# A change to a kernel

A Trainium2 kernel in raw Bass. Each change is traced through the code before it is run; then its result is given, and at the end why.

## The inputs

From the reference program:

~~~python
kernel_name = 'mk_perceiver_d1_seqx_r8_638a38'
~~~

The reference program's inputs, by name, type and shape:

~~~text
x: float32 [128, 32, 256]
ctx_1024: float32 [128, 257, 128]
L0_xattn_Wq: float32 [256, 2048]
L0_xattn_Wk: float32 [128, 2048]
L0_xattn_Wv: float32 [128, 2048]
L0_xattn_Wo: float32 [2048, 256]
L0_xattn_gq: float32 [128]
L0_xattn_gk: float32 [128]
L0_attn_mu_x: float32 [256]
L0_attn_Wx1: float32 [256, 160]
L0_attn_Wx2: float32 [5, 32, 256]
L0_attn_Wr: float32 [256, 128]
L0_attn_Ww1: float32 [256, 64]
L0_attn_Ww2: float32 [64, 128]
L0_attn_bw: float32 [128]
L0_attn_Wk: float32 [256, 128]
L0_attn_Wv: float32 [256, 256]
L0_attn_Wg: float32 [256, 256]
L0_attn_bonus: float32 [32, 4]
L0_attn_gn_w: float32 [8]
L0_attn_gn_b: float32 [8]
L0_attn_Wo: float32 [256, 256]
L0_ffn_w_gate: float32 [1024, 256]
L0_ffn_w_up: float32 [1024, 256]
L0_ffn_w_down: float32 [256, 1024]
~~~

## The kernel

This version passes the check below. Parts that the changes do not touch are left out, as marked.

~~~python
from contextlib import ExitStack
import concourse.bass as bass
from concourse import mybir
F32=mybir.dt.float32; F32R=mybir.dt.float32r; BF16=mybir.dt.bfloat16; I32=mybir.dt.int32
ACT=mybir.ActivationFunctionType; ALU=mybir.AluOpType; AX=mybir.AxisListType
P=128
def new_semaphore(nc, held, name):
    held.append(nc.alloc_semaphore(name))
    return held[-1]
def ge(eng, sem, val):
    if isinstance(val, int) and val <= 0: return
    eng.wait_ge(sem, val)
def wait_apart(eng, mark, const, *waits):
    for sem, val in waits:
# ... lines 15 to 19 left out
def make_identity(eng, ident, sem):
    eng.memset(ident[:, :], 0.0).then_inc(sem, 1)
# ... lines 22 to 28 stand in the diff
    GROUPS = B // 4
    HALF = 4 * P
    CH = N // 2
    with ExitStack() as st:
        sb = lambda n, s, d: st.enter_context(nc.sbuf_tensor(n, s, d))
# ... lines 34 to 40 stand in the diff
        ct_hi = [sb(f"kn_ct_hi{i}", [P, HALF], F32R) for i in range(2)]
        ct_lo = [sb(f"kn_ct_lo{i}", [P, HALF], F32R) for i in range(2)]
        sq = [sb(f"kn_sq{i}", [P, CH], F32) for i in range(2)]
        ssq = [sb(f"kn_ssq{i}", [P, 8 * H], F32) for i in range(2)]
        ms = sb("kn_ms", [P, 8 * H], F32)
        rk = [sb(f"kn_rk{i}", [P, 8 * H], F32) for i in range(2)]
# ... lines 47 to 60 left out
        keys_ready, sq_ready, ssq_ready = sem("keys_ready"), sem("sq_ready"), sem("ssq_ready")
# ... lines 62 to 68 stand in the diff
            sp.dma_start(wk[:, :], wk_dram).then_inc(wk_loaded, 16)
# ... lines 70 to 75 left out
            def store_rk(i, s):
                g = 2 * i + s
                sp.wait_ge(rkt_copied, g + 1)
                for half in range(2):
                    dst = rk_dram[bass.ds(4 * g, 4), :, half * P:(half + 1) * P].rearrange("b h s -> (b h) s")
                    sp.dma_start(dst, rkT[s][4 * half * H:4 * (half + 1) * H, :]).then_inc(rkt_stored[s], 16)
# ... lines 82 to 87 stand in the diff
                    store_rk(i, s)
# ... lines 89 to 92 left out
            sp.wait_ge(step_ready, 4 * GROUPS + 4)
# ... lines 94 to 99 stand in the diff
        def _(pe):
# ... lines 101 to 276 left out
PER = 8
def query_norms(nc, held, x_dram, wq_hi, wq_lo, xT_dram, rq_dram):
    B, SQ, DIM = x_dram.shape
    N = wq_hi.shape[2]
    H = N // P
    PARTS = N // 512
    TILES = B * SQ // P
    x_tok = x_dram.rearrange("b q d -> (b q) d")
    with ExitStack() as st:
        def sb(n, s, d=F32): return st.enter_context(nc.sbuf_tensor("qn_" + n, s, d))
        def pb(n): return st.enter_context(nc.psum_tensor("qn_" + n, [P, 512], F32))
# ... lines 288 to 295 stand in the diff
        qss = [sb(f"qss{n}", [P, H]) for n in range(2)]
        ms = sb("ms", [P, H])
        rq = sb("rq", [P, TILES, H])
# ... lines 299 to 304 left out
        stats_ready, mv_ready, norm_ready, xln_ready = sem("stats_ready"), sem("mv_ready"), sem("norm_ready"), sem("xln_ready")
# ... lines 306 to 334 left out
            def queries(t, c):
                m = PARTS * t + c
                ge(pe, qsq_ready, m - 3)
                r = slice(c * 512, (c + 1) * 512)
                for a in range(2):
                    hi, lo = xT_hi[t % 2][:, a, :], xT_lo[t % 2][:, a, :]
                    pe.matmul(b_q[m % 4][:, :], hi, wq_hi[:, a, r], start=(a == 0), stop=False)
                    pe.matmul(b_q[m % 4][:, :], hi, wq_lo[:, a, r], start=False, stop=False)
                    mm = pe.matmul(b_q[m % 4][:, :], lo, wq_hi[:, a, r], start=False, stop=(a == 1))
                mm.then_inc(q_ready, 1)
# ... lines 345 to 354 left out
        def _(act):
            def normalise(t):
# ... lines 357 to 363 stand in the diff
                ge(act, q_ready, PARTS * (t - 1))
# ... lines 365 to 382 left out
        def _(dve):
            def statistics(t):
                n = t % 2
# ... lines 386 to 393 stand in the diff
                ge(dve, q_ready, PARTS * (t - 1))
# ... lines 395 to 397 left out
            def sums(t, c):
# ... lines 399 to 401 left out
                dve.wait_ge(qsq_ready, m + 1)
# ... lines 403 to 426 stand in the diff
                pool.wait_ge(norm_ready, 3 * t + 2)
                pool.tensor_scalar(shift[n][:, :], mv[n][:, 0:1], rstd[n][:, 0:1], -1.0, ALU.mult, ALU.mult).then_inc(norm_ready, 1)
            def inverse_root(t):
                pool.wait_ge(qss_ready, PARTS * (t + 1))
                ge(pool, rq_ready, 2 * t)
# ... lines 432 to 452 stand in the diff
    QUADS = B // 4
    W = SKV + 1
    SCALE = float(P) ** -0.5
    x_tok = x_dram.rearrange("b q d -> (b q) d")
    x1_tok = x1_dram.rearrange("b q d -> (b q) d")
    with ExitStack() as st:
# ... lines 459 to 477 stand in the diff
# ... lines 478 to 481 left out
# ... lines 482 to 500 stand in the diff
                        if last != "k":
                            pe.wait_ge(act_done, by("act", n - 8))
# ... lines 503 to 510 stand in the diff
                            mm = pe.transpose(b[:, u * P:(u + 1) * P], wq[:, a, h * P:(h + 1) * P], ident[:, :])
# ... lines 512 to 525 left out
# ... lines 526 to 532 stand in the diff
                    mm.then_inc(filled, 1)
            @block.scalar
            def _(act):
                for n, (kind, k) in enumerate(STEPS):
# ... lines 537 to 546 left out
                    if kind == "vo":
                        out = vo_hi[:, 2 * k:2 * k + 2, :].rearrange("p h i -> p (h i)")
# ... lines 549 to 555 stand in the diff
                for n, (kind, k) in enumerate(STEPS):
# ... lines 557 to 572 left out
        xT = [sb(f"xT{n}", [P, 2, 2, TOK], F32R) for n in range(2)]
        rq_rows = [sb(f"rq_rows{n}", [P, 2, 4, 4], F32) for n in range(2)]
        u_hi, u_lo = sb("u_hi", [P, PER, 4, 4 * SQ], F32R), sb("u_lo", [P, PER, 4, 4 * SQ], F32R)
        rows = [sb(f"rows{n}", [P, 2, C], F32) for n in range(4)]
# ... lines 577 to 595 stand in the diff
# ... lines 596 to 598 left out
        rk_loaded, xT_loaded, rq_loaded, ps_stored, ps_loaded, xres_loaded, x1_stored = \
# ... lines 600 to 605 stand in the diff
# ... lines 606 to 611 left out
        def live(b, n=B):
            return not isinstance(b, int) or 0 <= b < n
        def run(engine, slot):
# ... lines 615 to 618 left out
# ... lines 619 to 625 stand in the diff
        def pairs_ahead(b, bb):
            if isinstance(b, int) and not 0 <= b < B - PER:
                return ()
            n = bb % PER
            return (n - 1, n) if n == PER - 1 else (n - 1,) if n else ()
# ... lines 631 to 636 stand in the diff
# ... lines 637 to 643 left out
        def _(sp):
# ... lines 645 to 658 left out
            def load_rq(i, n):
                ge(sp, sc_used, 4 * PER * (i - 1))
                sp.dma_start(rq_rows[n][:, :, :, :].rearrange("p t g b -> p (t g b)"),
                             rq_dram[bass.ds(i, 1), :, :].rearrange("i p n -> p (i n)")).then_inc(rq_loaded[n], 16)
            def store_stray(Q, n):
# ... lines 664 to 671 stand in the diff
                    sp.dma_start(vs_rows[n][w * 64:(w + 1) * 64, 0, :].bitcast(F32),
                                 vs_dram[0, bass.ds(4 * Q, 4), :, :].rearrange("b h d -> (b h) d")).then_inc(ps_loaded[n], 16)
# ... lines 674 to 679 left out
            def slot(b, bb, r):
                if live(b + 2):
# ... lines 682 to 688 stand in the diff
                    if live(i + 2, SBS):
                        load_x(i + 2, bb // PER)
                if bb % 4 == 2 and live(quad(bb, r) - 1, QUADS):
# ... lines 692 to 694 left out
                    ge(sp, x1_ready, Q - 1)
# ... lines 696 to 703 stand in the diff
# ... lines 704 to 720 left out
        def _(pe):
# ... lines 722 to 726 left out
            def queries(bank, n, x, odd):
                for k in range(2):
                    h = 2 * n + k
                    for a in range(2):
                        mm = triple(bank[:, k * TOK:(k + 1) * TOK], (qk_hi[:, a, h, :], qk_lo[:, a, h, :]),
# ... lines 732 to 782 stand in the diff
                if part == 0:
                    pe.wait_ge(olo_ready, 4 * Q + 4)
# ... lines 785 to 787 left out
                if part == 3:
                    pe.wait_ge(ps_loaded[n], 16 * 11 * uses)
# ... lines 790 to 816 stand in the diff
# ... lines 817 to 821 left out
            for k in range(H // 2):
                ge(pe, vslo_ready, k - 1)
                for v in range(2):
                    mm = triple(b_p[k % 2][:, v * DIM:(v + 1) * DIM], (stray_hi[:, :], stray_lo[:, :]), (vo_hi[:, 2 * k + v, :], vo_lo[:, 2 * k + v, :]))
# ... lines 826 to 831 stand in the diff
            def queries(bank, odd, n, done):
                act.wait_ge(u_ready, done)
                act.activation(u_pair(u_hi, odd, n), bank[:, :].rearrange("p (h b q) -> p h b q", h=2, b=PER), ACT.Copy).then_inc(uhi_ready, 1)
# ... lines 835 to 864 stand in the diff
                    if c == 0:
# ... lines 866 to 873 stand in the diff
                queries(b_u0[n % 4], 0, n, n + 1)
# ... lines 875 to 883 left out
        def _(dve):
            def queries(bank, odd, n, done):
                dve.wait_ge(uhi_ready, done)
                dve.tensor_tensor(u_pair(u_lo, odd, n), bank[:, :].rearrange("p (h b q) -> p h b q", h=2, b=PER), u_pair(u_hi, odd, n).bitcast(F32),
                                  ALU.subtract).then_inc(ulo_ready, 1)
            def ctx_lo(b, bb):
# ... lines 890 to 906 stand in the diff
                c, q = bb % 4, bb // 4 % 2
                dve.wait_ge(ohi_ready, b + 1)
                if c == 0:
                    ge(dve, out_ready, quad(bb, r) - 1)
                w = slice(c * SQ, (c + 1) * SQ)
# ... lines 912 to 919 stand in the diff
                        dve.wait_ge(out_ready, Q + 1)
# ... lines 921 to 952 stand in the diff
# ... lines 953 to 967 left out
        def _(pool):
# ... lines 969 to 975 left out
            def last_key(b, bb):
                n = bb % 2
                wait_apart(pool, cell(12 + n), const, (sc_ready, 4 * b - 4))
                for w, s in ((cT_hi, stray_hi), (cT_lo, stray_lo)):
# ... lines 980 to 988 stand in the diff
# ... lines 989 to 994 left out
def time_mixing(nc, held, x1_dram, mu_dram, wx1_dram, wx2_dram, wr_dram, ww1_dram, ww2_dram, bw_dram, wk_dram, wv_dram,
                wg_dram, bonus_dram, gw_dram, gb_dram, wo_dram, x2_dram):
    B, SQ, DIM = x1_dram.shape
    NMIX, RLO = wx2_dram.shape[0:2]
    NH, HQK = bonus_dram.shape
    DK, DV, GLO = wr_dram.shape[1], wv_dram.shape[1], ww1_dram.shape[1]
    HV = gw_dram.shape[0]
    ST = HQK * HV
    T = 4
    GROUPS = SQ // T
    TOK = T * B
    ORDER = [1, 0, 2, 3, 4]
    with ExitStack() as st:
        def sb(n, s, d=F32): return st.enter_context(nc.sbuf_tensor("tm_" + n, s, d))
        def pb(n, w=512): return st.enter_context(nc.psum_tensor("tm_" + n, [P, w], F32))
        def sem(n): return new_semaphore(nc, held, "tm_" + n)
        ident = sb("ident", [P, P])
        wx1 = sb("wx1", [P, 2, NMIX * RLO])
        wx2, wx2l = sb("wx2", [P, DIM]), sb("wx2l", [RLO, DIM])
        wr, wk, wv, wg = sb("wr", [P, 2, DK]), sb("wk", [P, 2, DK]), sb("wv", [P, 2, DV]), sb("wg", [P, 2, DV])
        ww1, ww2 = sb("ww1", [P, 2, GLO]), sb("ww2", [GLO + 1, DK])
        wo = sb("wo", [P, 2, DIM])
# ... lines 1017 to 1022 left out
        total, nmean, ssq, rstd, shiftn = (sb(w, [P, T]) for w in ("total", "nmean", "ssq", "rstd", "shiftn"))
        varx = sb("varx", [P, T])
        xT = [sb(f"xT{n}", [P, 2, B + TOK]) for n in range(2)]
# ... lines 1026 to 1030 left out
        rk = [sb(f"rk{n}", [P, T, 2 * DK]) for n in range(2)]
# ... lines 1032 to 1045 left out
        S = pb("S", ST * NH)
# ... lines 1047 to 1049 left out
        sum_ready, nmean_ready, ssq_ready, norm_ready, xn_ready = (sem(n) for n in ("sum_ready", "nmean_ready", "ssq_ready", "norm_ready", "xn_ready"))
# ... lines 1051 to 1062 left out
        def live(j):
            return 0 <= j < GROUPS
# ... lines 1065 to 1195 left out
            def statistics(j):
                n = j % 2
                act.wait_ge(xg_loaded[n], 16 * (j // 2 + 1))
                ge(act, nmean_ready, j)
                for t in range(T):
                    s = act.activation(junk[:, t, :], xg[n][:, t, :], ACT.Copy, accum_out=total[:, t:t + 1])
                s.then_inc(sum_ready, 1)
                act.wait_ge(nmean_ready, j + 1)
                ge(act, norm_ready, 3 * j)
                for t in range(T):
                    s = act.activation(junk[:, t, :], xg[n][:, t, :], ACT.Square, bias=nmean[:, t:t + 1], accum_out=ssq[:, t:t + 1])
                s.then_inc(ssq_ready, 1)
# ... lines 1208 to 1485 left out
    B, SQ, DIM = x2_dram.shape
# ... lines 1487 to 1489 left out
    TILES = SQ
    with ExitStack() as st:
        def sb(n, s, d=F32, stack=st): return stack.enter_context(nc.sbuf_tensor("ff_" + n, s, d))
        def pb(n, w=512, stack=st): return stack.enter_context(nc.psum_tensor("ff_" + n, [P, w], F32))
        def sem(n): return new_semaphore(nc, held, "ff_" + n)
        ident, identb = sb("ident", [P, P]), sb("identb", [P, P], BF16)
# ... lines 1496 to 1579 left out
        stats, mv, rstd = [sb(f"stats{n}", [P, 6]) for n in range(4)], [sb(f"mv{n}", [P, 2]) for n in range(4)], [sb(f"rstd{n}", [P, 2]) for n in range(4)]
        hT = sb("hT", [P, DIM])
        amax, top, inv, s, cg, cu = ([sb(f"{w}{n}", [P, 1]) for n in range(4)] for w in ("amax", "top", "inv", "s", "cg", "cu"))
# ... lines 1583 to 1590 left out
        b_x, b_y, b_g, b_u = pb("b_x"), pb("b_y"), pb("b_g"), pb("b_u")
# ... lines 1592 to 1596 left out
        stats_ready, mv_ready, rstd_ready = sem("stats_ready"), sem("mv_ready"), sem("rstd_ready")
# ... lines 1598 to 1608 left out
        def live(t):
            return not isinstance(t, int) or 0 <= t < TILES
# ... lines 1611 to 1768 left out
            def statistics(t, n):
                dve.wait_ge(x_loaded[n % 4], 16 * ((t - n % 4) // 4 + 1) if isinstance(t, int) else 4 * (t - n % 4) + 16)
                dve.bn_stats(stats[n % 4][:, :], x[n % 4][:, :]).then_inc(stats_ready, 1)
                wait_apart(dve, cell(n % 4), None, (stats_ready, t + 1), (rstd_ready, 2 * (t - 3)))
                dve.bn_aggr(mv[n % 4][:, :], stats[n % 4][:, :]).then_inc(mv_ready, 1)
# ... lines 1774 to 1840 left out
            def inverse_std(t, n):
                wait_apart(pool, cell(4 + n % 4), const, (mv_ready, t + 1), (quant, QN * (t - 4) + 4))
                pool.tensor_scalar(rstd[n % 4][:, 0:1], mv[n % 4][:, 1:2], EPS, None, ALU.add).then_inc(rstd_ready, 1)
                pool.wait_ge(rstd_ready, 2 * t + 1)
                pool.tensor_tensor(rstd[n % 4][:, 1:2], rstd[n % 4][:, 0:1], mhalf[:, :], ALU.pow).then_inc(rstd_ready, 1)
# ... lines 1846 to 1854 left out
def perceiver_layer(nc, x, ctx, wq, wk, wv, wo, gq, gk, mu, wx1, wx2, wr, ww1, ww2, bw, twk, twv, twg, bonus, gn_w, gn_b, two,
                    w_gate, w_up, w_down, hadamard, out):
    B, SQ, DIM = x.shape
    heads = wk.shape[1] // P
    rk = nc.dram_tensor("key_norms", [B, heads, (ctx.shape[1] + 3) // 4 * 4], F32).ap()
    x1 = nc.dram_tensor("x_after_attention", [B, SQ, DIM], F32).ap()
    x2 = nc.dram_tensor("x_after_mixing", [B, SQ, DIM], F32).ap()
    xT = nc.dram_tensor("normed_columns", [B // PER, P, 2, 2, PER * SQ // P, P], F32).ap()
    rq = nc.dram_tensor("query_norms", [B // PER, P, PER * heads // 4], F32).ap()
# ... lines 1864 to 1875 stand in the diff
    held = []
# ... lines 1877 to 1882 left out
def kernel(**inputs):
# ... lines 1884 to 1891 left out
    rows = _np.arange(128)
    shared = rows[:, None] & rows[None, :]
    odd = sum((shared >> bit) & 1 for bit in range(7)) & 1
    arrays["in_hadamard_dram"] = _np.where(odd, -1.0, 1.0).astype(_np.float32)
    for name, a in arrays.items():
        args.append(nc.dram_tensor(name, a.shape, _mybir.dt.from_np(a.dtype), kind="ExternalInput").ap())
# ... lines 1898 to 1901 left out
~~~

## The check

Each version is built for the chip and then run in the instruction-level simulator with its race detector on. The run must end, and the outputs must be finite and agree with the reference within bounds. A version can fail by a data race, a semaphore race, a deadlock, NaN or inf, wrong values, a read of memory that it has not written, or a refusal by the build. The simulator fills memory that was never written with NaN and refuses most reads of bytes that still belong to an earlier tile. The race detector takes semaphore waits and drains, with what follows from them, as order. Queue order serves between TensorE's matmuls and transposes, except in the row-tile case below; on another engine it does not order a compute instruction's write after an earlier compute instruction's read, whatever the distance. It also counts as data races, when nothing orders them, two engines on one PSUM bank and 32-partition quadrant, reads included; two matmuls from different row tiles of one tiling mode into one bank and quadrant; and two Pool instructions in which different Q7 cores both read or both write the same 16 partitions, the cores being counted from each operand's start partition. A wait on an engine's compute instruction covers its earlier compute instructions. Most reads of SBUF or PSUM bytes last written under another tensor's name are refused, padding included.

## Change 1, to the kernel above

~~~diff
--- before.py
+++ after.py
@@ -22,7 +22,7 @@
     eng.wait_ge(sem, 1)
     eng.affine_select(out=ident[:, :], in_=ident[:, :], compare_op=ALU.not_equal, fill=1.0,
                       base=0, pattern=[[-1, P]], channel_multiplier=1).then_inc(sem, 1)
-def key_norms(nc, held, ctx_dram, wk_dram, rk_dram, wq_dram, wq, wq_hi, wq_lo):
+def key_norms(nc, held, ctx_dram, wk_dram, rk_dram, wq_dram, wv_dram, wo_dram, wq, wk, wv, wo, wq_hi, wq_lo):
     B, SKV, C = ctx_dram.shape
     N = wk_dram.shape[1]
     H = N // P
@@ -34,7 +34,6 @@
         pb = lambda n, s, d: st.enter_context(nc.psum_tensor(n, s, d))
         sem = lambda n: new_semaphore(nc, held, n)
         ident = sb("kn_ident", [P, P], F32)
-        wk = sb("kn_wk", [P, N], F32)
         wk_hi = sb("kn_wk_hi", [P, N], F32R)
         wk_lo = sb("kn_wk_lo", [P, N], F32R)
         rows = [sb(f"kn_rows{i}", [P, 8, C], F32) for i in range(2)]
@@ -62,7 +61,7 @@
         ms_ready, rkt_ready, rkt_copied = sem("ms_ready"), sem("rkt_ready"), sem("rkt_copied")
         rkt_stored = [sem(f"rkt_stored{i}") for i in range(2)]
         stray_stored = sem("stray_stored")
-        wq_loaded, wq_split = sem("wq_loaded"), sem("wq_split")
+        wq_loaded, wq_split, wvo_loaded = sem("wq_loaded"), sem("wq_split"), sem("wvo_loaded")
         block = st.enter_context(nc.Block())
         @block.sync
         def _(sp):
@@ -82,6 +81,8 @@
             load_rows(0, 0)
             load_rows(0, 1)
             sp.dma_start(wq[:, :, :], wq_dram.rearrange("(a p) n -> p a n", p=P)).then_inc(wq_loaded, 16)
+            sp.dma_start(wv[:, :], wv_dram).then_inc(wvo_loaded, 16)
+            sp.dma_start(wo[:, :, :], wo_dram.rearrange("(h p) n -> p h n", p=P)).then_inc(wvo_loaded, 16)
             with sp.Fori(0, GROUPS // 2 - 1) as i:
                 for s in range(2):
                     load_rows(i + 1, s)
@@ -94,6 +95,7 @@
             sp.dma_start(rk_dram[:, :, 2 * P:2 * P + 1], rk[0][0:B, 0:H].rearrange("p (h o) -> p h o", o=1),
                          allow_slow_non_contiguous=True).then_inc(stray_stored, 16)
             sp.wait_ge(stray_stored, 16)
+            sp.wait_ge(wvo_loaded, 32)
             for s in range(2):
                 sp.wait_ge(rkt_stored[s], 16 * 2 * (GROUPS // 2))
         @block.tensor
@@ -288,8 +290,8 @@
         def sem(n): return new_semaphore(nc, held, "qn_" + n)
         ident, mhalf = sb("ident", [P, P]), sb("mhalf", [P, H])
         x = [sb(f"x{n}", [P, DIM]) for n in range(4)]
-        stats, mv = [sb(f"stats{n}", [P, 6]) for n in range(2)], [sb(f"mv{n}", [P, 2]) for n in range(2)]
-        varx, rstd, shift = ([sb(f"{w}{n}", [P, 1]) for n in range(2)] for w in ("varx", "rstd", "shift"))
+        stats, mv = [sb(f"stats{n}", [P, 6]) for n in range(2)], [sb(f"mv{n}", [P, 2]) for n in range(4)]
+        varx, rstd, shift = ([sb(f"{w}{n}", [P, 1]) for n in range(4)] for w in ("varx", "rstd", "shift"))
         xln = [sb(f"xln{n}", [P, DIM]) for n in range(2)]
         xT_hi, xT_lo = ([sb(f"xT_{w}{n}", [P, 2, P], F32R) for n in range(2)] for w in ("hi", "lo"))
         qsq = [sb(f"qsq{n}", [P, 512]) for n in range(4)]
@@ -357,7 +359,7 @@
                 n = t % 2
                 act.wait_ge(norm_ready, 3 * (t + 1))
                 ge(act, x_turned, t - 1)
-                act.activation(xln[n][:, :], x[t % 4][:, :], ACT.Identity, bias=shift[n][:, 0:1], scale=rstd[n][:, 0:1]).then_inc(xln_ready, 1)
+                act.activation(xln[n][:, :], x[t % 4][:, :], ACT.Identity, bias=shift[t % 4][:, 0:1], scale=rstd[t % 4][:, 0:1]).then_inc(xln_ready, 1)
             def x_hi(t):
                 n = t % 2
                 act.wait_ge(x_turned, t + 1)
@@ -386,8 +388,8 @@
                 dve.wait_ge(x_loaded[t % 4], 16 * (t // 4 + 1))
                 dve.bn_stats(stats[n][:, :], x[t % 4][:, :]).then_inc(stats_ready, 1)
                 dve.wait_ge(stats_ready, t + 1)
-                ge(dve, norm_ready, 3 * (t - 1))
-                dve.bn_aggr(mv[n][:, :], stats[n][:, :]).then_inc(mv_ready, 1)
+                ge(dve, norm_ready, 3 * (t - 3))
+                dve.bn_aggr(mv[t % 4][:, :], stats[n][:, :]).then_inc(mv_ready, 1)
             def x_lo(t):
                 n = t % 2
                 dve.wait_ge(xhi_ready, t + 1)
@@ -403,24 +405,24 @@
                 dve.tensor_reduce(qss[t % 2][:, 4 * c:4 * c + 4], qsq[m % 4][:, :].rearrange("p (h d) -> p h d", d=P), AX.X, ALU.add)\
                     .then_inc(qss_ready, 1)
             dve.memset(mhalf[:, :], -0.5).then_inc(const_ready, 1)
-            statistics(0)
-            statistics(1)
+            for t in range(3):
+                statistics(t)
             x_lo(0)
             for t in range(TILES):
                 for c in range(PARTS):
                     sums(t, c)
                     if c == 0 and t + 1 < TILES:
                         x_lo(t + 1)
-                    if c == 1 and t + 2 < TILES:
-                        statistics(t + 2)
+                    if c == 1 and t + 3 < TILES:
+                        statistics(t + 3)
         @block.gpsimd
         def _(pool):
             make_identity(pool, ident, ident_ready)
             pool.wait_ge(const_ready, 1)
             def inverse_std(t):
-                n = t % 2
+                n = t % 4
                 pool.wait_ge(mv_ready, t + 1)
-                ge(pool, xln_ready, t - 1)
+                ge(pool, xln_ready, t - 3)
                 pool.tensor_scalar(varx[n][:, :], mv[n][:, 1:2], 1e-5, None, ALU.add).then_inc(norm_ready, 1)
                 pool.wait_ge(norm_ready, 3 * t + 1)
                 pool.tensor_tensor(rstd[n][:, :], varx[n][:, :], mhalf[:, 0:1], ALU.pow).then_inc(norm_ready, 1)
@@ -432,21 +434,21 @@
                 pool.tensor_scalar(ms[:, :], qss[t % 2][:, :], 1.0 / P, 1e-5, ALU.mult, ALU.add).then_inc(rq_ready, 1)
                 pool.wait_ge(rq_ready, 2 * t + 1)
                 pool.tensor_tensor(rq[:, t, :], ms[:, :], mhalf[:, :], ALU.pow).then_inc(rq_ready, 1)
-            inverse_std(0)
-            inverse_std(1)
+            for t in range(3):
+                inverse_std(t)
             for t in range(TILES):
-                if t + 2 < TILES:
-                    inverse_std(t + 2)
+                if t + 3 < TILES:
+                    inverse_std(t + 3)
                 inverse_root(t)
             pool.wait_ge(rq_ready, 2 * TILES)
             for b in range(4):
                 for h in range(4):
                     src = rq[b * SQ:(b + 1) * SQ, :, :].rearrange("p t (g h) -> p t g h", h=4)[:, :, :, h]
                     pool.tensor_copy(rq_rows[h * SQ:(h + 1) * SQ, :, :, b], src).then_inc(rows_ready, 1)
-def cross_attention(nc, held, x_dram, ctx_dram, wq_dram, wk_dram, wv_dram, wo_dram, gq_dram, gk_dram, rk_dram, xT_dram, rq_dram, vs_dram, ps_dram, x1_dram):
+def cross_attention(nc, held, x_dram, ctx_dram, wq, wk, wv, wo, qk_hi, qk_lo, vo_hi, vo_lo, gq_dram, gk_dram, rk_dram, xT_dram, rq_dram, vs_dram, ps_dram, x1_dram, weights, ident):
     B, SQ, DIM = x_dram.shape
     SKV, C = ctx_dram.shape[1:]
-    N = wq_dram.shape[1]
+    N = wk.shape[1]
     H = N // P
     SBS = B // PER
     TOK = PER * SQ
@@ -459,19 +461,13 @@
         def sb(n, s, d, stack=st): return stack.enter_context(nc.sbuf_tensor("ca_" + n, s, d))
         def pb(n, s, d, stack=st): return stack.enter_context(nc.psum_tensor("ca_" + n, s, d))
         def sem(n): return new_semaphore(nc, held, "ca_" + n)
-        ident = sb("ident", [P, P], F32)
-        qk_hi, qk_lo = sb("qk_hi", [P, 2, H, P], F32R), sb("qk_lo", [P, 2, H, P], F32R)
-        vo_hi, vo_lo = sb("vo_hi", [P, H, DIM], F32R), sb("vo_lo", [P, H, DIM], F32R)
-        with ExitStack() as sw:
-            wq = sb("wq", [P, 2, N], F32, sw)
-            wk, wv = sb("wk", [P, N], F32, sw), sb("wv", [P, N], F32, sw)
-            wo = sb("wo", [P, H, DIM], F32, sw)
+        with weights as sw:
             wqT = sb("wqT", [P, H, 2 * P], F32, sw)
             wkT, wvT = sb("wkT", [P, H, P], F32, sw), sb("wvT", [P, H, P], F32, sw)
             gq, gk, gain = sb("gq", [P, 1], F32, sw), sb("gk", [P, 1], F32, sw), sb("gain", [P, 1], F32, sw)
             bank = [pb(f"wbank{n}", [P, 512], F32, sw) for n in range(8)]
             ident_ready = sem("ident_ready")
-            q_loaded, kv_loaded, o_loaded = sem("q_loaded"), sem("kv_loaded"), sem("o_loaded")
+            gains_loaded = sem("gains_loaded")
             filled, act_done, dve_done = sem("filled"), sem("act_done"), sem("dve_done")
             gain_ready = sem("gain_ready")
             STEPS = [("q", n) for n in range(8)] + [("k", n) for n in range(4)] + [("v", n) for n in range(4)] \
@@ -482,19 +478,14 @@
             block = sw.enter_context(nc.Block())
             @block.sync
             def _(sp):
-                sp.dma_start(wq[:, :, :], wq_dram.rearrange("(a p) n -> p a n", p=P)).then_inc(q_loaded, 16)
-                sp.dma_start(wk[:, :], wk_dram).then_inc(kv_loaded, 16)
-                sp.dma_start(wv[:, :], wv_dram).then_inc(kv_loaded, 16)
-                sp.dma_start(gq[:, :], gq_dram.rearrange("(p a) -> p a", a=1)).then_inc(kv_loaded, 16)
-                sp.dma_start(gk[:, :], gk_dram.rearrange("(p a) -> p a", a=1)).then_inc(kv_loaded, 16)
-                sp.dma_start(wo[:, :, :], wo_dram.rearrange("(h p) n -> p h n", p=P)).then_inc(o_loaded, 16)
+                sp.dma_start(gq[:, :], gq_dram.rearrange("(p a) -> p a", a=1)).then_inc(gains_loaded, 16)
+                sp.dma_start(gk[:, :], gk_dram.rearrange("(p a) -> p a", a=1)).then_inc(gains_loaded, 16)
             @block.gpsimd
             def _(pool):
                 make_identity(pool, ident, ident_ready)
             @block.tensor
             def _(pe):
                 pe.wait_ge(ident_ready, 2)
-                pe.wait_ge(q_loaded, 16)
                 for n, (kind, k) in enumerate(STEPS):
                     if n >= 8:
                         last = STEPS[n - 8][0]
@@ -503,8 +494,6 @@
                         if last in ("k", "qk", "vo"):
                             pe.wait_ge(dve_done, by("dve", n - 8))
                     b = bank[n % 8]
-                    if n == 8:
-                        pe.wait_ge(kv_loaded, 64)
                     if kind == "q":
                         for u in range(4):
                             h, a = 2 * k + u // 2, u % 2
@@ -526,7 +515,6 @@
                     if kind == "vo":
                         if k == 0:
                             pe.wait_ge(act_done, by("act", 15))
-                            pe.wait_ge(o_loaded, 16)
                         for u in range(2):
                             h = 2 * k + u
                             mm = pe.matmul(b[:, u * DIM:(u + 1) * DIM], wvT[:, h, :], wo[:, h, :], start=True, stop=True)
@@ -549,7 +537,7 @@
                     act.activation(out, b[:, :], ACT.Copy).then_inc(act_done, 1)
             @block.vector
             def _(dve):
-                dve.wait_ge(kv_loaded, 64)
+                dve.wait_ge(gains_loaded, 32)
                 dve.scalar_tensor_tensor(out=gain[:, :], in0=gq[:, :], scalar=SCALE, in1=gk[:, :],
                                          op0=ALU.mult, op1=ALU.mult).then_inc(gain_ready, 1)
                 dve.wait_ge(gain_ready, 1)
@@ -577,19 +565,20 @@
         row_hi, row_lo = ([sb(f"row_{w}{n}", [P, 2, C], F32R) for n in range(4)] for w in ("hi", "lo"))
         rk = [sb(f"rk{n}", [P, 4, SKV], F32) for n in range(2)]
         cT_hi, cT_lo = ([sb(f"cT_{w}{n}", [P, W], F32R) for n in range(2)] for w in ("hi", "lo"))
-        sc = [sb(f"sc{n}", [P, 4, SKV], F32) for n in range(2)]
+        sc = [sb(f"sc{n}", [P, 4, SKV], F32) for n in range(4)]
         top, low, den, rden = ([sb(f"{w}{n}", [P, 4], F32) for n in range(2)] for w in ("top", "low", "den", "rden"))
         pT_hi, pT_lo = sb("pT_hi", [P, 2, 512], F32R), sb("pT_lo", [P, 2, 512], F32R)
-        ps_hi, ps_lo = ([sb(f"ps_{w}{n}", [4, 512], F32R) for n in range(2)] for w in ("hi", "lo"))
+        pl = [sb(f"pl{n}", [P, 4, 4], F32) for n in range(2)]
+        ps_hi, ps_lo = ([sb(f"ps_{w}{n}", [16, P], F32R) for n in range(2)] for w in ("hi", "lo"))
         ps_diag = [sb(f"ps_diag{n}", [P, P], F32R) for n in range(2)]
         vs_rows = [sb(f"vs_rows{n}", [P, 2, DIM], F32R) for n in range(2)]
         oT_hi, oT_lo = ([sb(f"oT_{w}{n}", [P, H, P], F32R) for n in range(2)] for w in ("hi", "lo"))
         xres = [sb(f"xres{n}", [P, DIM], F32) for n in range(2)]
         x1 = [sb(f"x1_{n}", [P, DIM], F32) for n in range(2)]
         b_sc = [pb(f"b_sc{n}", [P, 512], F32) for n in range(2)]
-        b_last, b_out = pb("b_last", [P, 512], F32), pb("b_out", [P, 512], F32)
+        b_u, b_out = pb("b_u", [P, 512], F32), pb("b_out", [P, 512], F32)
         b_p = [pb(f"b_p{n}", [P, 512], F32) for n in range(2)]
-        b_cols, b_val = pb("b_cols", [P, 512], F32), pb("b_val", [P, 512], F32)
+        b_ctx, b_val = pb("b_ctx", [P, 512], F32), pb("b_val", [P, 512], F32)
         b_u0 = [b_sc[0], b_sc[1], b_val, b_out]
         stray_loaded, stray_turned, stray_split = sem("stray_loaded"), sem("stray_turned"), sem("stray_split")
         const_ready, diag_ready = sem("const_ready"), sem("diag_ready")
@@ -600,6 +589,7 @@
             ([sem(f"{w}{n}") for n in range(2)] for w in ("rk_loaded", "xT_loaded", "rq_loaded", "ps_stored", "ps_loaded", "xres_loaded", "x1_stored"))
         u_ready, uhi_ready, ulo_ready = sem("u_ready"), sem("uhi_ready"), sem("ulo_ready")
         c_turned, chi_ready, clo_ready, cs_ready = sem("c_turned"), sem("chi_ready"), sem("clo_ready"), sem("cs_ready")
+        pl_ready, pl_turned = sem("pl_ready"), sem("pl_turned")
         sc_ready, sc_used, low_ready, exp_ready = sem("sc_ready"), sem("sc_used"), sem("low_ready"), sem("exp_ready")
         rden_ready, norm_ready, split_ready = sem("rden_ready"), sem("norm_ready"), sem("split_ready")
         p_turned, phi_ready, plo_ready, pshi_ready, pslo_ready = (sem(n) for n in ("p_turned", "phi_ready", "plo_ready", "pshi_ready", "pslo_ready"))
@@ -619,7 +609,7 @@
             with engine.Fori(1, ROUNDS - 1) as r:
                 body(r)
             body(ROUNDS - 1)
-            for b in range(B, B + 10):
+            for b in range(B, B + 11):
                 slot(b, b - B, ROUNDS)
         def quad(bb, r):
             return 4 * r + bb // 4
@@ -631,6 +621,10 @@
         def pairs_before(b, bb):
             n = b + PER - (bb % PER != 0)
             return min(n, B) if isinstance(b, int) else n
+        def next_odd(bb):
+            return 1 - bb // PER % 2
+        def pair_bank(n):
+            return b_ctx if n == PER - 1 else b_u
         def u_pair(w, odd, n):
             half = slice(n % 2 * 2 * SQ, (n % 2 + 1) * 2 * SQ)
             cells = w[:, n // 2 * 2:n // 2 * 2 + 2, :, half].rearrange("p r c x -> p (r c) x") if odd else w[:, :, n // 2, half]
@@ -664,8 +658,7 @@
                 sp.wait_ge(pshi_ready, Q + 1)
                 sp.wait_ge(pslo_ready, Q + 1)
                 for w, tile in enumerate((ps_hi[n], ps_lo[n])):
-                    sp.dma_start(ps_dram[bass.ds(Q, 1), w, :, :, :].rearrange("o c g x -> g (o c) x"),
-                                 tile[:, :].rearrange("g (c x) -> g c x", c=4).bitcast(F32)).then_inc(ps_stored[n], 16)
+                    sp.dma_start(ps_dram[bass.ds(Q, 1), w, :, :, :].rearrange("o c g x -> (o c g) x"), tile[:, :].bitcast(F32)).then_inc(ps_stored[n], 16)
             def load_stray(Q, n, done):
                 ge(sp, out_ready, Q - 1)
                 for w in range(2):
@@ -682,7 +675,7 @@
                     load_rows(b + 2, (bb + 2) % 4)
                 if live(b + 1):
                     load_rk(b + 1, (bb + 1) % 2)
-                if bb % PER == 1 and live(b):
+                if bb % PER == 3 and live(b):
                     i = 2 * r + bb // PER
                     if live(i + 1, SBS):
                         load_rq(i + 1, 1 - bb // PER)
@@ -696,8 +689,8 @@
                     sp.dma_start(xres[n][:, :], x_tok[bass.ds(Q * P, P), :]).then_inc(xres_loaded[n], 16)
                 if bb % 4 == 3 and live(quad(bb, r) - 1, QUADS):
                     load_stray(quad(bb, r) - 1, (bb // 4 + 1) % 2, 32 * (2 * r + (bb // 4 - 1) // 2 + 1))
-                if bb % 4 == 3 and live(quad(bb, r) - 2, QUADS):
-                    Q, n = quad(bb, r) - 2, bb // 4 % 2
+                if bb % 4 == 0 and live(quad(bb, r) - 3, QUADS):
+                    Q, n = quad(bb, r) - 3, (bb // 4 + 1) % 2
                     sp.wait_ge(x1_ready, Q + 1)
                     sp.dma_start(x1_tok[bass.ds(Q * P, P), :], x1[n][:, :]).then_inc(x1_stored[n], 16)
             sp.dma_start(stray[0:B, :], ctx_dram[:, 2 * P, :]).then_inc(stray_loaded, 16)
@@ -732,51 +725,47 @@
                                     (x_columns(x, 0, a, odd), x_columns(x, 1, a, odd)), a == 0, a == 1)
                 mm.then_inc(u_ready, 1)
             def queries_ahead(b, bb, r, n):
-                odd = 1 - bb // PER
+                odd = next_odd(bb)
                 if n == 0:
                     pe.wait_ge(xT_loaded[odd], 16 * (r + bb // PER + 1))
-                pe.wait_ge(clo_ready, b + 2)
                 if n == PER - 1:
-                    pe.wait_ge(ulo_ready, b + PER)
-                queries(b_cols, n, xT[odd], odd)
+                    pe.wait_ge(clo_ready, b + 2)
+                else:
+                    pe.wait_ge(ulo_ready, pairs_before(b, bb))
+                queries(pair_bank(n), n, xT[odd], odd)
             def turn_ctx(b, bb):
                 n = bb % 4
                 pe.wait_ge(rows_loaded[n], 16 * ((b - n) // 4 + 1) if isinstance(b, int) else 4 * (b - n) + 16)
-                ge(pe, clo_ready, b)
-                ge(pe, ulo_ready, pairs_before(b - 1, bb - 1) if not isinstance(b, int) or b > 0 else 0)
                 for a in range(2):
-                    mm = pe.transpose(b_cols[:, a * P:(a + 1) * P], rows[n][:, a, :], ident[:, :])
+                    mm = pe.transpose(b_ctx[:, a * P:(a + 1) * P], rows[n][:, a, :], ident[:, :])
                 mm.then_inc(c_turned, 1)
+            def turn_last(Q, n):
+                pe.wait_ge(pl_ready, 4 * Q + 4)
+                pe.transpose(b_ctx[0:16, 2 * P:3 * P], pl[n][:, :, :].rearrange("p c g -> p (c g)"), ident[:, :]).then_inc(pl_turned, 1)
             def scores(b, bb, g):
                 n = bb % 2
                 if g == 0:
                     pe.wait_ge(chi_ready, b + 1)
                     pe.wait_ge(clo_ready, b + 1)
                     pe.wait_ge(cs_ready, 2 * b + 2)
-                    if bb % PER == 0:
-                        pe.wait_ge(uhi_ready, b + PER)
-                        pe.wait_ge(ulo_ready, b + PER)
+                if bb % PER == 0:
+                    pe.wait_ge(ulo_ready, b + 2 * g + 2)
                 ge(pe, sc_used, 4 * b + g - 1)
                 triple(b_sc[g % 2][:, 0:W], (u_batch(u_hi, bb, g), u_batch(u_lo, bb, g)), (cT_hi[n][:, :], cT_lo[n][:, :])).then_inc(sc_ready, 1)
             def turn_p(b, bb):
                 pe.wait_ge(norm_ready, b + 1)
-                s = sc[bb % 2]
+                s = sc[bb % 4]
                 for k in range(2):
                     ge(pe, plo_ready, 2 * b + k - 1)
                     for g in range(4):
                         mm = pe.transpose(b_p[k][:, g * P:(g + 1) * P], s[:, g, k * P:(k + 1) * P], ident[:, :])
                     mm.then_inc(p_turned, 1)
-                c = bb % 4
-                if c == 0:
-                    ge(pe, pslo_ready, b // 4 if isinstance(b, int) else quad(bb, turn_p.r))
-                pe.transpose(b_last[0:4, c * P:(c + 1) * P], s[:, :, 2 * P], ident[:, :]).then_inc(p_turned, 1)
             def values(b, bb):
                 n = bb % 4
                 pe.wait_ge(split_ready, 2 * b + 2)
-                pe.wait_ge(phi_ready, 2 * b + 2)
-                pe.wait_ge(plo_ready, 2 * b + 2)
                 ge(pe, olo_ready, b)
                 for k in range(2):
+                    pe.wait_ge(plo_ready, 2 * b + k + 1)
                     mm = triple(b_val[:, :], (row_hi[n][:, k, :], row_lo[n][:, k, :]), (pT_hi[:, k, :], pT_lo[:, k, :]), k == 0, k == 1)
                 mm.then_inc(val_ready, 1)
             def outputs(Q, n, part, uses):
@@ -790,27 +779,30 @@
                     pe.matmul(b_out[:, 0:DIM], ps_diag[n][:, :], vs_rows[n][:, 0, :], start=False, stop=False)
                     pe.matmul(b_out[:, 0:DIM], ps_diag[n][0:64, :], vs_rows[n][0:64, 1, :], start=False, stop=True).then_inc(out_ready, 1)
             def slot(b, bb, r):
-                Q = quad(bb - 6, r)
-                turn_p.r = r
-                if live(b + 1):
-                    turn_ctx(b + 1, bb + 1)
+                if live(b):
+                    scores(b, bb, 0)
+                    scores(b, bb, 1)
                 if live(b - 2):
                     turn_p(b - 2, bb - 2)
                 if live(b):
-                    scores(b, bb, 0)
-                    scores(b, bb, 1)
+                    scores(b, bb, 2)
+                    scores(b, bb, 3)
+                Q = quad(bb - 6, r)
+                ge(pe, clo_ready, b + 1 if live(b) else B)
+                if bb % PER == 0 and live(b):
+                    ge(pe, ulo_ready, pairs_before(b, bb))
+                if bb % 4 == 2 and live(Q, QUADS):
+                    pe.wait_ge(pslo_ready, Q + 1)
+                if bb % 4 == 1 and live(quad(bb - 5, r), QUADS):
+                    turn_last(quad(bb - 5, r), (bb - 5) // 4 % 2)
+                if live(b + 1):
+                    turn_ctx(b + 1, bb + 1)
                 if live(Q, QUADS):
                     outputs(Q, (bb - 6) // 4 % 2, (bb - 6) % 4, 2 * r + (bb - 6) // 8 + 1)
-                if live(b):
-                    scores(b, bb, 2)
-                    scores(b, bb, 3)
-                ahead = pairs_ahead(b, bb)
-                if ahead:
-                    queries_ahead(b, bb, r, ahead[0])
                 if live(b - 2):
                     values(b - 2, bb - 2)
-                if ahead[1:]:
-                    queries_ahead(b, bb, r, ahead[1])
+                for n in pairs_ahead(b, bb):
+                    queries_ahead(b, bb, r, n)
             pe.wait_ge(stray_loaded, 16)
             pe.transpose(b_out[:, 0:B], stray[0:B, :], ident[0:B, 0:B]).then_inc(stray_turned, 1)
             pe.wait_ge(xT_loaded[0], 16)
@@ -826,6 +818,7 @@
                 mm.then_inc(vs_ready, 1)
             pe.wait_ge(vslo_ready, H // 2)
             turn_ctx(0, 0)
+            pe.wait_ge(ulo_ready, H // 2)
             run(pe, slot)
         @block.scalar
         def _(act):
@@ -835,30 +828,29 @@
             def ctx_hi(b, bb):
                 act.wait_ge(c_turned, b + 1)
                 ge(act, sc_ready, 4 * b - 4)
-                act.activation(cT_hi[bb % 2][:, 0:2 * P], b_cols[:, 0:2 * P], ACT.Copy).then_inc(chi_ready, 1)
+                act.activation(cT_hi[bb % 2][:, 0:2 * P], b_ctx[:, 0:2 * P], ACT.Copy).then_inc(chi_ready, 1)
             def slot(b, bb, r):
+                for k, n in enumerate(pairs_ahead(b - 1, bb - 1)):
+                    queries(pair_bank(n), next_odd(bb - 1), n, b - 1 + PER + k)
                 if live(b - 2):
                     ge(act, val_ready, b - 2)
                     for k in range(2):
-                        act.wait_ge(p_turned, 3 * (b - 2) + k + 1)
+                        act.wait_ge(p_turned, 2 * (b - 2) + k + 1)
                         act.activation(pT_hi[:, k, :], b_p[k][:, :], ACT.Copy).then_inc(phi_ready, 1)
                 if live(b + 1):
                     ctx_hi(b + 1, bb + 1)
-                if live(b - 2) and (bb - 2) % 4 == 3:
-                    Q, n = quad(bb - 2, r), (bb - 2) // 4 % 2
-                    act.wait_ge(p_turned, 3 * (b - 2) + 3)
-                    ge(act, ps_stored[n], 32 * (2 * r + (bb - 2) // 8))
-                    act.activation(ps_hi[n][:, :], b_last[0:4, :], ACT.Copy).then_inc(pshi_ready, 1)
+                if bb % 4 == 1:
+                    Q, n = quad(bb - 5, r), (bb - 5) // 4 % 2
+                    if live(Q, QUADS):
+                        act.wait_ge(pl_turned, Q + 1)
+                        ge(act, ps_stored[n], 32 * (2 * r + (bb - 5) // 8))
+                        act.activation(ps_hi[n][:, :], b_ctx[0:16, 2 * P:3 * P], ACT.Copy).then_inc(pshi_ready, 1)
                 if live(b):
                     act.wait_ge(low_ready, b + 1)
                     n = bb % 2
                     for g in range(4):
-                        act.activation(sc[n][:, g, :], sc[n][:, g, :], ACT.Exp, bias=low[n][:, g:g + 1], scale=1.0,
+                        act.activation(sc[bb % 4][:, g, :], sc[bb % 4][:, g, :], ACT.Exp, bias=low[n][:, g:g + 1], scale=1.0,
                                        accum_out=den[n][:, g:g + 1]).then_inc(exp_ready, 1)
-                ahead = pairs_ahead(b, bb)
-                if ahead:
-                    act.wait_ge(sc_ready, 4 * b + 4)
-                    queries(b_cols, 1 - bb // PER, ahead[0], b + PER)
                 if live(b - 2):
                     c, q = (bb - 2) % 4, (bb - 2) // 4 % 2
                     act.wait_ge(val_ready, b - 1)
@@ -866,8 +858,6 @@
                         ge(act, out_ready, quad(bb - 2, r) - 1)
                     act.activation(oT_hi[q][:, :, c * SQ:(c + 1) * SQ], b_val[:, :].rearrange("p (h q) -> p h q", q=SQ), ACT.Copy)\
                         .then_inc(ohi_ready, 1)
-                if ahead[1:]:
-                    queries(b_cols, 1 - bb // PER, ahead[1], b + PER + 1)
             act.wait_ge(stray_turned, 1)
             act.activation(stray_hi[:, :], b_out[:, 0:B], ACT.Copy).then_inc(stray_split, 1)
             for n in range(H // 2):
@@ -890,17 +880,17 @@
                 n = bb % 2
                 dve.wait_ge(chi_ready, b + 1)
                 ge(dve, sc_ready, 4 * b - 4)
-                dve.tensor_tensor(cT_lo[n][:, 0:2 * P], b_cols[:, 0:2 * P], cT_hi[n][:, 0:2 * P].bitcast(F32), ALU.subtract)\
+                dve.tensor_tensor(cT_lo[n][:, 0:2 * P], b_ctx[:, 0:2 * P], cT_hi[n][:, 0:2 * P].bitcast(F32), ALU.subtract)\
                     .then_inc(clo_ready, 1)
             def scaled(b, bb, r, g):
                 n, i = bb % 2, bb // PER % 2
                 waits = [(sc_ready, 4 * b + g + 1)]
                 if g == 0:
-                    waits += [(rk_loaded[n], 64 * ((b - n) // 2 + 1) if isinstance(b, int) else 32 * (b - n) + 64), (p_turned, 3 * b - 3)]
+                    waits += [(rk_loaded[n], 64 * ((b - n) // 2 + 1) if isinstance(b, int) else 32 * (b - n) + 64), (p_turned, 2 * b - 6)]
                 if g == 0 and bb % PER == 0:
                     waits += [(rq_loaded[i], 16 * (r + 1))]
                 wait_apart(dve, cell(g + 4 * (bb % 2)), None, *waits)
-                dve.tensor_tensor_reduce(sc[n][:, g, :], b_sc[g % 2][:, 0:SKV], rk[n][:, g, :],
+                dve.tensor_tensor_reduce(sc[bb % 4][:, g, :], b_sc[g % 2][:, 0:SKV], rk[n][:, g, :],
                                          rq_rows[i][:, bb % PER // 4, g, bb % 4:bb % 4 + 1], -3.0e38, ALU.mult, ALU.max,
                                          top[n][:, g:g + 1]).then_inc(sc_used, 1)
             def out_lo(b, bb, r):
@@ -912,8 +902,9 @@
                 dve.tensor_tensor(oT_lo[q][:, :, w], b_val[:, :].rearrange("p (h q) -> p h q", q=SQ), oT_hi[q][:, :, w].bitcast(F32), ALU.subtract)\
                     .then_inc(olo_ready, 1)
             def slot(b, bb, r):
-                if live(b - 3):
-                    out_lo(b - 3, bb - 3, r)
+                def queries_lo():
+                    for k, n in enumerate(pairs_ahead(b - 1, bb - 1)):
+                        queries(pair_bank(n), next_odd(bb - 1), n, b - 1 + PER + k)
                 if (bb - 10) % 4 == 0:
                     Q, n = quad(bb - 10, r), (bb - 10) // 4 % 2
                     if live(Q, QUADS):
@@ -921,32 +912,40 @@
                         dve.wait_ge(xres_loaded[n], 16 * (2 * r + (bb - 10) // 8 + 1))
                         ge(dve, x1_stored[n], 16 * (2 * r + (bb - 10) // 8))
                         dve.tensor_tensor(x1[n][:, :], b_out[:, 0:DIM], xres[n][:, :], ALU.add).then_inc(x1_ready, 1)
-                if live(b - 1):
-                    m = (bb - 1) % 2
-                    dve.wait_ge(exp_ready, 4 * b)
-                    ge(dve, norm_ready, b - 2)
-                    dve.reciprocal(rden[m][:, :], den[m][:, :]).then_inc(rden_ready, 1)
                 if live(b):
                     scaled(b, bb, r, 0)
                     scaled(b, bb, r, 1)
+                if bb % PER == 0:
+                    queries_lo()
+                if live(b):
+                    scaled(b, bb, r, 2)
+                    scaled(b, bb, r, 3)
+                    dve.wait_ge(sc_used, 4 * b + 4)
+                    dve.tensor_scalar(low[bb % 2][:, :], top[bb % 2][:, :], -1.0, None, ALU.mult).then_inc(low_ready, 1)
                 if live(b - 2):
                     ge(dve, val_ready, b - 2)
                     for k in range(2):
                         dve.wait_ge(phi_ready, 2 * (b - 2) + k + 1)
                         dve.tensor_tensor(pT_lo[:, k, :], b_p[k][:, :], pT_hi[:, k, :].bitcast(F32), ALU.subtract).then_inc(plo_ready, 1)
+                if bb % PER:
+                    queries_lo()
+                Q = quad(bb - 5, r)
+                last = bb % 4 == 1 and live(Q, QUADS)
+                if last:
+                    dve.wait_ge(pshi_ready, Q + 1)
                 if live(b + 1):
                     ctx_lo(b + 1, bb + 1)
+                if last:
+                    n = (bb - 5) // 4 % 2
+                    ge(dve, ps_stored[n], 32 * (2 * r + (bb - 5) // 8))
+                    dve.tensor_tensor(ps_lo[n][:, :], b_ctx[0:16, 2 * P:3 * P], ps_hi[n][:, :].bitcast(F32), ALU.subtract).then_inc(pslo_ready, 1)
                 if live(b):
-                    scaled(b, bb, r, 2)
-                    scaled(b, bb, r, 3)
-                    dve.wait_ge(sc_used, 4 * b + 4)
-                    dve.tensor_scalar(low[bb % 2][:, :], top[bb % 2][:, :], -1.0, None, ALU.mult).then_inc(low_ready, 1)
-                if live(b - 2) and (bb - 2) % 4 == 3:
-                    Q, n = quad(bb - 2, r), (bb - 2) // 4 % 2
-                    dve.wait_ge(pshi_ready, Q + 1)
-                    dve.tensor_tensor(ps_lo[n][:, :], b_last[0:4, :], ps_hi[n][:, :].bitcast(F32), ALU.subtract).then_inc(pslo_ready, 1)
-                for k, n in enumerate(pairs_ahead(b, bb)):
-                    queries(b_cols, 1 - bb // PER, n, b + PER + k)
+                    m = bb % 2
+                    dve.wait_ge(exp_ready, 4 * b + 4)
+                    ge(dve, norm_ready, b - 1)
+                    dve.reciprocal(rden[m][:, :], den[m][:, :]).then_inc(rden_ready, 1)
+                if live(b - 2):
+                    out_lo(b - 2, bb - 2, r)
             for w in ps_diag:
                 dve.memset(w[:, :].bitcast(F32), 0.0).then_inc(diag_ready, 1)
             for w in (cT_hi, cT_lo):
@@ -980,9 +979,14 @@
                     pool.tensor_copy(w[n][:, 2 * P:2 * P + 1], s[:, bass.ds(b, 1)].bitcast(F32)).then_inc(cs_ready, 1)
             def slot(b, bb, r):
                 if live(b - 1):
-                    m = (bb - 1) % 2
+                    m, c, n = (bb - 1) % 2, (bb - 1) % 4, (bb - 1) // 4 % 2
+                    probs = sc[c]
+                    if c == 0:
+                        ge(pool, pl_turned, quad(bb - 1, r) - 1)
                     pool.wait_ge(rden_ready, b)
-                    pool.tensor_tensor(sc[m][:, :, :], sc[m][:, :, :], rden[m][:, :].unsqueeze(2).broadcast_to((P, 4, SKV)), ALU.mult)\
+                    pool.tensor_tensor(pl[n][:, c, :], probs[:, :, 2 * P], rden[m][:, :], ALU.mult).then_inc(pl_ready, 1)
+                    pool.wait_ge(pl_ready, b)
+                    pool.tensor_tensor(probs[:, :, :], probs[:, :, :], rden[m][:, :].unsqueeze(2).broadcast_to((P, 4, SKV)), ALU.mult)\
                         .then_inc(norm_ready, 1)
                 if live(b + 1):
                     last_key(b + 1, bb + 1)
@@ -1864,12 +1868,20 @@
     vs = nc.dram_tensor("last_values", [2, B, heads, DIM], F32).ap()
     ps = nc.dram_tensor("last_weights", [B // 4, 2, 4, heads // 4, 4 * SQ], F32).ap()
     held = []
+    N = wk.shape[1]
     with ExitStack() as st:
-        wq_raw = st.enter_context(nc.sbuf_tensor("wq_raw", [P, 2, wq.shape[1]], F32))
-        wq_hi, wq_lo = (st.enter_context(nc.sbuf_tensor(n, [P, 2, wq.shape[1]], F32R)) for n in ("wq_hi", "wq_lo"))
-        key_norms(nc, held, ctx, wk, rk, wq, wq_raw, wq_hi, wq_lo)
-        query_norms(nc, held, x, wq_hi, wq_lo, xT, rq)
-    cross_attention(nc, held, x, ctx, wq, wk, wv, wo, gq, gk, rk, xT, rq, vs, ps, x1)
+        qk_hi, qk_lo = (st.enter_context(nc.sbuf_tensor(n, [P, 2, heads, P], F32R)) for n in ("qk_hi", "qk_lo"))
+        vo_hi, vo_lo = (st.enter_context(nc.sbuf_tensor(n, [P, heads, DIM], F32R)) for n in ("vo_hi", "vo_lo"))
+        ident = st.enter_context(nc.sbuf_tensor("ca_ident", [P, P], F32))
+        weights = ExitStack()
+        wq_raw = weights.enter_context(nc.sbuf_tensor("wq_raw", [P, 2, N], F32))
+        wk_raw, wv_raw = (weights.enter_context(nc.sbuf_tensor(n, [P, N], F32)) for n in ("wk_raw", "wv_raw"))
+        wo_raw = weights.enter_context(nc.sbuf_tensor("wo_raw", [P, heads, DIM], F32))
+        with ExitStack() as sq:
+            wq_hi, wq_lo = (sq.enter_context(nc.sbuf_tensor(n, [P, 2, N], F32R)) for n in ("wq_hi", "wq_lo"))
+            key_norms(nc, held, ctx, wk, rk, wq, wv, wo, wq_raw, wk_raw, wv_raw, wo_raw, wq_hi, wq_lo)
+            query_norms(nc, held, x, wq_hi, wq_lo, xT, rq)
+        cross_attention(nc, held, x, ctx, wq_raw, wk_raw, wv_raw, wo_raw, qk_hi, qk_lo, vo_hi, vo_lo, gq, gk, rk, xT, rq, vs, ps, x1, weights, ident)
     nc.all_engine_barrier()
     nc.clear_and_free_semaphores(held)
     nc.all_engine_barrier()
~~~

### Trace

1. Hunks in order.
 - key_norms takes raw wk, wv, wo and drops its own wk. It adds `wvo_loaded` with two loads and a wait for 32.
 - query_norms: mv, varx, rstd and shift get four buffers, and statistics and inverse_std run three tiles ahead.
 - cross_attention takes preloaded weights, ident and the qk/vo tiles. `gains_loaded` replaces three semaphores, and two PE waits go.
 - sc gets four buffers. New: pl, pl_ready, pl_turned. ps_hi/lo become [16, P]. b_last and b_cols become b_u and b_ctx.
 - SP: store_stray layout, load_rq later, x1 store later, tail of 11 slots.
 - PE, ACT and DVE slots are reordered, Pool's gains the pl multiply, and p_turned counts 2 per batch.
 - The caller nests the allocations.

2. Allocation order. The outer stack holds qk, vo and ident, then `weights` holds the raw tiles, then `sq` opens and closes, then cross_attention runs `with weights as sw` and closes it before its later tiles. No printed cross_attention allocation precedes that `with`, so release is last in, first out. Every raw tile is written once: wq and wk in key_norms as before, wv and wo by the added DMAs. `sp.wait_ge(wvo_loaded, 32)` needs both full 16s. The names stay the same, so no read crosses to another tensor's bytes.

3. Space, H=16, DIM=256, C=128. In key_norms: qk/vo 65536, ident 512, raw 49152, wq_hi/lo 32768, making 147968. Visible kn tiles add about 44000, so about 192000 against about 212,800 usable. In the main phase sc adds 8224, pl 128, and ps loses 6144: growth of 2208 on roughly 198500 visible. The remaining allocations are left out, so neither total can be finished; the visible parts fit.

4. query_norms with two stats buffers and three tiles ahead: can bn_stats(2) overwrite stats[0] before bn_aggr(0) has read it? statistics(1) ran `dve.wait_ge(stats_ready, 2)`, and bn_stats(1) sits behind bn_aggr(0) on that engine, so the wait covers the aggregate. For statistics(t+3) the wait of statistics(t+2) covers bn_aggr(t+1) likewise. mv[t%4]: `norm_ready, 3*(t-3)` means inverse_std(t-4) has finished. rstd/shift: `xln_ready, t-3` means xln(t-4) has been written, so its rstd and shift have been read. Pool at t waits for mv_ready t+4, which DVE gives in loop t at c==1, before anything there needs inverse_root(t). The SP loader is left out.

5. Weight block. Removed waits on q, kv and o loads: those bytes landed under waits in earlier blocks. DVE waits `gains_loaded, 32`, both gain DMAs.

6. Pair counts. Eight pairs come first. Slot 1 issues pair 0 with done = 1+8 = 9; slot 7 issues pairs 6 and 7, done 15 and 16; slot 9 gives 17. ACT and DVE take them one slot later with `b - 1 + PER + k`: at b=8 that gives 15, 16. At bb=0 of a round, bb-1=-1 gives n=7 and next_odd 0, the next even superblock. At b=0, -1 yields (). At b=B-8 the argument B-9 still yields (6, 7); later ones yield ().

7. The removed `act.wait_ge(sc_ready, 4*b+4)` guarded u_hi against scores still reading. Now ACT waits u_ready from a PE matmul issued after all four scores of that slot; completion of it covers those earlier matmuls. For pairs 6 and 7, written in slot 8 while scores(8, 0) runs: the odd layout writes rows 6, 7 (`n // 2 * 2`), and the even layout writes group 3. Scores wait `ulo_ready, b+2g+2`, that is 10, 12, 14, 16. Group 3 thus waits for them; groups 0–2 read other bytes if u_batch (left out) mirrors u_pair.

8. Does slot 8 deadlock? scores(8,3) needs ulo 16. DVE runs queries_lo between scaled(1) and scaled(2), needing uhi 16 from ACT's slot start, needing u_ready from PE slot 7. Pair 7 there waits clo_ready 9, from ctx_lo(8) in DVE slot 7. The chain runs backward only.

9. b_u: pair n waits `pairs_before`: slot 1 asks 8, slot 7 asks 14, slot 9 asks 16; each covers the last DVE read of b_u. b_ctx: pair 7 waits clo b+2, and slot 8 asks ulo 16 before turn_ctx(9). The Trainium skill's PSUM page makes two engines in one bank and quadrant a collision, reads included, so the new columns 2P:3P need care. In slot 4Q+5 PE issues turn_last then turn_ctx; ACT waits c_turned, copies, waits pl_turned, copies; DVE waits pshi_ready Q+1 before ctx_lo. ACT is therefore out of the bank. PE's next write is slot 4Q+6, after clo and `pslo_ready, Q+1`.

10. Last-key path. Pool writes pl[:, c, :] for b-1 and then waits `pl_ready, b` before scaling probs in place. turn_last waits 4Q+4, met in Pool slot 4Q+4. Reuse of pl[n]: pl_turned Q-1 means quad Q-2 was turned. The transposed rows are 4c+g, and the store's "(o c g) x" lands as [c, g, x], the old DRAM order. ps_stored at bb=1: n=1, 2r-1 earlier stores, correct for Q=4r-1; at bb=5, 2r. SP's store in slot 4Q+6 follows pslo in slot 4Q+5. In the tail, turn_last for the last quad is bb=1.

11. sc with four buffers: scaled(b) waits `p_turned, 2b-6`, which is both turns of b-4; b=3 gives 0. turn_p no longer reads column 2P, and Pool's pl read precedes norm. den: ACT's exp(b) waits low_ready b+1, behind reciprocal(b-1). rden: norm_ready b-1 is batch b-2. top: the previous exp wait orders the low read of b-2.

12. values drops its phi wait; `plo_ready, 2b+k+1` follows phi through DVE. out_lo(b-2) in slot b gives olo 4Q+4 in slot 4Q+5, before outputs(Q) in slot 4Q+6. DVE's exp wait needs ACT's ctx_hi(b+1) and pshi, both given by PE without out_lo(b-2) of that slot. x1(Q): DVE slot 4Q+10, store 4Q+12; the last is B+8, inside B..B+10.

13. Preamble: turn_ctx(0) uses b_ctx, untouched before; `pe.wait_ge(ulo_ready, H // 2)` frees the b_u0 banks for scores.

14. No fault stands. The riskiest new access is DVE and ACT sharing b_ctx with turn_last, closed by `dve.wait_ge(pshi_ready, Q + 1)` and PE's pslo wait. Residual doubt lies in space and in the left-out helpers. The forecast is a pass.

Verdict before the run: it passes the check (chance of passing: 77 in 100).

### Result

The version passed the check. It also gave the right result on a Trainium2 chip.

## Why change 1 passed

A near version failed with a data race:

~~~text
PsumBankConflict: PSUM bank conflict (core 0): Activation READ(ca_b_ctx) and the earlier PE WRITE(ca_b_ctx) both use PSUM bank 6, partitions 0-31, and nothing orders them: the earlier instruction is PE instruction #4650 and engine Activation is only synchronized with PE instructions through #4649.
Prior Instruction I-6924 :  PE Matmult wait:S[ca_pl_ready]>=4 out=[dt.float32@ca_b_ctx_set+256:[[512, 16], [1, 128]]] in=[dt.float32@ca_ident_set:[[128, 128], [1, 128]], dt.float32@ca_pl0_set:[[16, 128], [1, 16]]] start_tensor_calc=True stop_tensor_calc=True is_transpose=True tile_size=(128, 32) tile_position=(0, 0)  update:S[ca_pl_turned]++1
[cut]
~~~

From that version to this one:

~~~diff
--- before.py
+++ after.py
@@ -734,12 +734,7 @@
                     pe.wait_ge(ulo_ready, pairs_before(b, bb))
                 queries(pair_bank(n), n, xT[odd], odd)
-            def turn_ctx(b, bb, Q):
+            def turn_ctx(b, bb):
                 n = bb % 4
                 pe.wait_ge(rows_loaded[n], 16 * ((b - n) // 4 + 1) if isinstance(b, int) else 4 * (b - n) + 16)
-                ge(pe, clo_ready, b)
-                if bb % PER == 1:
-                    pe.wait_ge(ulo_ready, pairs_before(b - 1, bb - 1))
-                if bb % 4 == 3 and Q is not None:
-                    pe.wait_ge(pslo_ready, Q + 1)
                 for a in range(2):
                     mm = pe.transpose(b_ctx[:, a * P:(a + 1) * P], rows[n][:, a, :], ident[:, :])
@@ -793,12 +788,14 @@
                     scores(b, bb, 2)
                     scores(b, bb, 3)
+                Q = quad(bb - 6, r)
+                ge(pe, clo_ready, b + 1 if live(b) else B)
+                if bb % PER == 0 and live(b):
+                    ge(pe, ulo_ready, pairs_before(b, bb))
+                if bb % 4 == 2 and live(Q, QUADS):
+                    pe.wait_ge(pslo_ready, Q + 1)
+                if bb % 4 == 1 and live(quad(bb - 5, r), QUADS):
+                    turn_last(quad(bb - 5, r), (bb - 5) // 4 % 2)
                 if live(b + 1):
-                    Q = quad(bb - 6, r)
-                    turn_ctx(b + 1, bb + 1, Q if live(Q, QUADS) else None)
-                if bb % 4 == 1:
-                    Q = quad(bb - 5, r)
-                    if live(Q, QUADS):
-                        turn_last(Q, (bb - 5) // 4 % 2)
-                Q = quad(bb - 6, r)
+                    turn_ctx(b + 1, bb + 1)
                 if live(Q, QUADS):
                     outputs(Q, (bb - 6) // 4 % 2, (bb - 6) % 4, 2 * r + (bb - 6) // 8 + 1)
@@ -821,5 +818,5 @@
                 mm.then_inc(vs_ready, 1)
             pe.wait_ge(vslo_ready, H // 2)
-            turn_ctx(0, 0, None)
+            turn_ctx(0, 0)
             pe.wait_ge(ulo_ready, H // 2)
             run(pe, slot)
~~~

The easiest place to break is PSUM bank `b_ctx`, which now holds both the turned context (columns 0 to 2P) and the last-key block (2P to 3P). The check counts two engines in one bank and 32-partition quadrant as a race, reads included; the Trainium skill's PSUM page makes it a hardware error.

In the near version `turn_ctx` was issued first and `turn_last` after it. The message names the write: PE #4650, waiting `ca_pl_ready]>=4` and updating `ca_pl_turned`, which is `turn_last` for quad 0. Activation was ordered only through #4649, likely the transpose that raises `c_turned`. The read is cut off; likely it is `ctx_hi` in the same slot, copying columns 0 to 2P while PE wrote 2P to 3P.

Here `turn_last(quad(bb - 5, r), (bb - 5) // 4 % 2)` stands before `turn_ctx(b + 1, bb + 1)`. By the check's rule that a wait on an engine's compute instruction covers its earlier compute instructions, `act.wait_ge(c_turned, b + 1)` now covers both writes. The waits on `clo_ready`, `ulo_ready` and `pslo_ready` moved out of `turn_ctx` to stand ahead of both. On DVE, `dve.wait_ge(pshi_ready, Q + 1)` holds `ctx_lo` until ACT has left the bank.

The trace in hindsight. The forecast was right. Step 9 decided it: it sets down "PE issues turn_last then turn_ctx; ACT waits c_turned", the order that the near version lacked, though it does not say that the wait therefore covers `turn_last`. Step 14 then credits the sharing to the `pshi_ready` and `pslo` waits. Those order DVE after ACT, and PE's write of slot 4Q+6 after both; the ACT and PE pair of the message is closed by the issue order with `c_turned`.

The counts recomputed from printed lines hold: pairs 15, 16 and 17, `2b-6`, growth of 2208 bytes, last x1 store at B+8. Step 1 miscounts the waits that go from PE's weight block: the diff removes three, on `q_loaded`, `kv_loaded` and `o_loaded`, not two. Step 5 names all three loads, so nothing rests on the slip. Steps 3, 4 and 7 rested partly on left-out allocations, the SP loader and `u_batch`; the pass settles those doubts for this version.

When a second producer's output is packed into a PSUM bank and quadrant that another engine already reads, check that the reader's first wait covers both writes, or that the later write waits until the reads are done, even where the columns differ; here issuing the added transpose before the one that raises the awaited semaphore decides it.
